# Square scratch of the attention row statistics, and ordering of the buffer shared by the attention residual and the token-shift difference, in a hand-synchronised AdaLN block kernel

A Trainium2 kernel in raw Bass, reviewed for correctness before it was run.

## The reference

~~~python
import numpy as np
import jax
import jax.numpy as jnp
def _softmax(x, axis=-1):
    return jax.nn.softmax(x, axis=axis)
def _gelu(x):
    return jax.nn.gelu(x, approximate=True)
def _silu(x):
    return jax.nn.silu(x)
def _sigmoid(x):
    return jax.nn.sigmoid(x)
def _layernorm(x, axis=-1, eps=1e-05):
    m = jnp.mean(x, axis=axis, keepdims=True)
    v = jnp.var(x, axis=axis, keepdims=True)
    return (x - m) / jnp.sqrt(v + eps)
def _scatter_add(tgt, idx, src, axis=0):
    return tgt.at[idx].add(src)
def _segment_sum(src, seg, n):
    return jax.ops.segment_sum(src, seg, n)
kernel_name = 'mk_adaln_d1_jaxref_r4_0bc225'
def setup_inputs(seed: int=0):
    np.random.seed(seed)
    _w = jnp.asarray
    def _L0_attn_setup():
        import jax, jax.numpy as jnp
        import numpy as np
        D_MODEL = 256
        N_HEAD = 8
        D_X = 64
        EPS = 1e-06
        key = jax.random.key(seed)
        ks = jax.random.split(key, 7)
        B, L = (4, 2048)
        x = jax.random.normal(ks[0], (B, L, D_MODEL), dtype=jnp.float32)
        s_qkv = 1.0 / np.sqrt(D_MODEL)
        w_qkv = jax.random.uniform(ks[1], (D_MODEL, 3 * N_HEAD * D_X), dtype=jnp.float32, minval=-s_qkv, maxval=s_qkv)
        b_qkv = jax.random.uniform(ks[2], (3 * N_HEAD * D_X,), dtype=jnp.float32, minval=-s_qkv, maxval=s_qkv)
        s_fc = 1.0 / np.sqrt(N_HEAD * D_X)
        w_fc = jax.random.uniform(ks[3], (N_HEAD * D_X, D_MODEL), dtype=jnp.float32, minval=-s_fc, maxval=s_fc)
        b_fc = jax.random.uniform(ks[4], (D_MODEL,), dtype=jnp.float32, minval=-s_fc, maxval=s_fc)
        gamma = jnp.ones((D_MODEL,), dtype=jnp.float32)
        beta = jnp.zeros((D_MODEL,), dtype=jnp.float32)
        return {'x': x, 'w_qkv': w_qkv, 'b_qkv': b_qkv, 'w_fc': w_fc, 'b_fc': b_fc, 'gamma': gamma, 'beta': beta}
    _L0_attn_in = _L0_attn_setup()
    def _L0_ffn_setup():
        import jax, jax.numpy as jnp
        import numpy as np
        DIM = 256
        def _reference_tuple_inner(x, W_r, W_k, W_v, mu_r, mu_k):
            B, T, C = x.shape
            x_prev = jnp.concatenate([jnp.zeros((B, 1, C), x.dtype), x[:, :-1, :]], axis=1)
            xr = mu_r * x + (1.0 - mu_r) * x_prev
            xk = mu_k * x + (1.0 - mu_k) * x_prev
            r = jax.nn.sigmoid(jnp.einsum('btc,dc->btd', xr, W_r))
            k = jnp.einsum('btc,dc->btd', xk, W_k)
            k_act = jnp.square(jax.nn.relu(k))
            out = r * jnp.einsum('btc,dc->btd', k_act, W_v)
            new_state = x[:, -1, :]
            return (out, new_state)
        key = jax.random.key(seed)
        ks = jax.random.split(key, 6)
        B, T, C = (8, 512, DIM)
        x = jax.random.normal(ks[0], (B, T, C), dtype=jnp.float32)
        s = 1.0 / np.sqrt(C)
        W_r = jax.random.uniform(ks[1], (C, C), jnp.float32, -s, s)
        W_k = jax.random.uniform(ks[2], (C, C), jnp.float32, -s, s)
        W_v = jax.random.uniform(ks[3], (C, C), jnp.float32, -s, s)
        mu_r = jax.random.uniform(ks[4], (C,), jnp.float32)
        mu_k = jax.random.uniform(ks[5], (C,), jnp.float32)
        return {'x': x, 'W_r': W_r, 'W_k': W_k, 'W_v': W_v, 'mu_r': mu_r, 'mu_k': mu_k}
    _L0_ffn_in = _L0_ffn_setup()
    _L0_c = _w((lambda *s: np.random.randn(*s).astype(np.float32) * 0.05)(8, 256))
    _L0_wmod = _w((lambda *s: np.random.randn(*s).astype(np.float32) * 0.05)(256, 6 * 256) * 256 ** (-0.5))
    _d = {'L0_attn_x': _L0_attn_in['x'], 'L0_attn_w_qkv': _L0_attn_in['w_qkv'], 'L0_attn_b_qkv': _L0_attn_in['b_qkv'], 'L0_attn_w_fc': _L0_attn_in['w_fc'], 'L0_attn_b_fc': _L0_attn_in['b_fc'], 'L0_attn_gamma': _L0_attn_in['gamma'], 'L0_attn_beta': _L0_attn_in['beta'], 'L0_ffn_W_r': _L0_ffn_in['W_r'], 'L0_ffn_W_k': _L0_ffn_in['W_k'], 'L0_ffn_W_v': _L0_ffn_in['W_v'], 'L0_ffn_mu_r': _L0_ffn_in['mu_r'], 'L0_ffn_mu_k': _L0_ffn_in['mu_k'], 'L0_c': _L0_c, 'L0_wmod': _L0_wmod}
    _x0 = _d['L0_attn_x']
    _d['L0_attn_x'] = jax.random.normal(jax.random.fold_in(jax.random.key(seed), 1), (8, 2048, 256), dtype=_x0.dtype)
    del _x0
    return _d
def reference(L0_attn_x, L0_attn_w_qkv, L0_attn_b_qkv, L0_attn_w_fc, L0_attn_b_fc, L0_attn_gamma, L0_attn_beta, L0_ffn_W_r, L0_ffn_W_k, L0_ffn_W_v, L0_ffn_mu_r, L0_ffn_mu_k, L0_c, L0_wmod):
    def _L0_attn_ref(x, w_qkv, b_qkv, w_fc, b_fc, gamma, beta):
        import jax, jax.numpy as jnp
        import numpy as np
        D_MODEL = 256
        N_HEAD = 8
        D_X = 64
        EPS = 1e-06
        B, L, D = x.shape
        H, dx = (N_HEAD, D_X)
        qkv = x @ w_qkv + b_qkv
        q, k, v = jnp.split(qkv, 3, axis=-1)
        q = q.reshape(B, L, H, dx).transpose(0, 2, 1, 3)
        k = k.reshape(B, L, H, dx).transpose(0, 2, 1, 3)
        v = v.reshape(B, L, H, dx).transpose(0, 2, 1, 3)
        scores = jnp.einsum('bhld,bhle->bhde', q, k) / jnp.sqrt(jnp.asarray(dx, x.dtype))
        attn = jax.nn.softmax(scores, axis=-1)
        out = jnp.einsum('bhld,bhde->bhle', v, attn)
        out = out.transpose(0, 2, 1, 3).reshape(B, L, H * dx)
        out = out @ w_fc + b_fc
        out = out + x
        mu = jnp.mean(out, axis=-1, keepdims=True)
        var = jnp.mean(jnp.square(out - mu), axis=-1, keepdims=True)
        out = (out - mu) * jax.lax.rsqrt(var + EPS) * gamma + beta
        return out
    def _L0_ffn_ref(x, W_r, W_k, W_v, mu_r, mu_k):
        import jax, jax.numpy as jnp
        import numpy as np
        DIM = 256
        def _reference_tuple_inner(x, W_r, W_k, W_v, mu_r, mu_k):
            B, T, C = x.shape
            x_prev = jnp.concatenate([jnp.zeros((B, 1, C), x.dtype), x[:, :-1, :]], axis=1)
            xr = mu_r * x + (1.0 - mu_r) * x_prev
            xk = mu_k * x + (1.0 - mu_k) * x_prev
            r = jax.nn.sigmoid(jnp.einsum('btc,dc->btd', xr, W_r))
            k = jnp.einsum('btc,dc->btd', xk, W_k)
            k_act = jnp.square(jax.nn.relu(k))
            out = r * jnp.einsum('btc,dc->btd', k_act, W_v)
            new_state = x[:, -1, :]
            return (out, new_state)
        return _reference_tuple_inner(x, W_r, W_k, W_v, mu_r, mu_k)[0]
    x = L0_attn_x
    mod = (_silu(L0_c) @ L0_wmod).reshape(L0_c.shape[0], 6, 1, -1)
    sa, ca, ga, sb, cb, gb = (mod[:, 0], mod[:, 1], mod[:, 2], mod[:, 3], mod[:, 4], mod[:, 5])
    ga = (2 * (ga >= 0) - 1) * jnp.maximum(jnp.abs(ga), 0.25)
    gb = (2 * (gb >= 0) - 1) * jnp.maximum(jnp.abs(gb), 0.25)
    h = _layernorm(x, axis=-1) * (1 + ca) + sa
    x = x + ga * _L0_attn_ref(h, L0_attn_w_qkv, L0_attn_b_qkv, L0_attn_w_fc, L0_attn_b_fc, L0_attn_gamma, L0_attn_beta)
    h = _layernorm(x, axis=-1) * (1 + cb) + sb
    x = x + gb * _L0_ffn_ref(h, L0_ffn_W_r, L0_ffn_W_k, L0_ffn_W_v, L0_ffn_mu_r, L0_ffn_mu_k)
    return x
_drawn_inputs = setup_inputs
def setup_inputs(seed=0):
    import zlib
    import numpy as np
    out = dict(_drawn_inputs(seed))
    spreads = {'L0_attn_gamma': (1.0, 0.2), 'L0_attn_beta': (0.0, 0.362)}
    factors = {'L0_attn_b_qkv': 5.515,
     'L0_attn_b_fc': 8.0,
     'L0_ffn_W_r': 8.0,
     'L0_ffn_W_k': 3.093,
     'L0_ffn_W_v': 2.83,
     'L0_ffn_mu_r': 8.0,
     'L0_ffn_mu_k': 5.086}
    for name, (base, spread) in spreads.items():
        noise = np.random.default_rng([zlib.crc32(name.encode()), seed]).standard_normal(out[name].shape)
        drawn = base * np.exp(spread * noise) if base else spread * noise
        out[name] = jnp.asarray(drawn.astype(out[name].dtype))
    for name, factor in factors.items():
        out[name] = (out[name] * factor).astype(out[name].dtype)
    return out
~~~

## The kernel before

This version failed with a data race:

~~~text
RaceCondition: Single-core race (core 0)
WRITE(sq_junk) without proper synchronization with prior op WRITE(sq_junk) which is Activation instruction #31, but this WRITE is only synchronized with Activation instructions through #30.
Prior Instruction I-750 : ACT Activation wait:S[att_done]>=R[Activation_tmp_747] out=[dt.float32@sq_junk_set:[[256, 128], [1, 256]], dt.float32@ssq_set:[[8, 128], [1, 1]]] in=[dt.float32@att0_set:[[512, 128], [1, 256]], 0, 0.0625, 0] func=ActivationFunctionType.Square 
Current Instruction I-751 : ACT Activation out=[dt.float32@sq_junk_set:[[256, 128], [1, 256]], dt.float32@ssq_set+1:[[8, 128], [1, 1]]] in=[dt.float32@att0_set+256:[[512, 128], [1, 256]], 0, 0.0625, 0] func=ActivationFunctionType.Square 
~~~

Parts that the change does not touch are left out, as marked.

~~~python
from contextlib import ExitStack
import concourse.bass as bass
from concourse import mybir
F32 = mybir.dt.float32
ALU = mybir.AluOpType
ACT = mybir.ActivationFunctionType
AX = mybir.AxisListType.X
P = 128
def adaln_block(nc, x, w_qkv, b_qkv, w_fc, b_fc, gamma, beta, w_r, w_k, w_v, mu_r, mu_k, c, wmod, out):
    B, L, D = x.shape
    HD = w_fc.shape[0]
    DX = 64
    H = HD // DX
    KD = D // P
    NP = H // 2
    CT = 512
    CH = L // CT
    NT = CT // P
    LAST = D - 1
    QK = 2 * HD
    SM_SCALE = float(DX) ** -0.5
    EPS_LN, EPS_ATT = 1e-5, 1e-6
    assert (KD, NP, NT, CH) == (2, 4, 4, 4)
    x_v = x.rearrange("b (j t p) d -> b j p t d", p=P, t=NT)
    out_v = out.rearrange("b (j t p) d -> b j p t d", p=P, t=NT)
    with ExitStack() as ctx:
        def sb(name, shape):
            return ctx.enter_context(nc.sbuf_tensor(name, shape, F32))
        def bank(name):
            return ctx.enter_context(nc.psum_tensor(name, [P, 512], F32))
        def sem(name):
            return ctx.enter_context(nc.semaphore(name))
        gram = bank("gram")
        tr = [bank(f"tr{h}") for h in range(KD)]
        att = [bank(f"att{q}") for q in range(2)]
        work = [bank(f"work{w}") for w in range(3)]
        ident = sb("ident", [P, P])
        ident_c = sb("ident_c", [P, KD, D])
        last_c = sb("last_c", [P, D])
        neg_half, half, quarter, eps_att = (sb(n, [P, NT]) for n in ("neg_half", "half", "quarter", "eps_att"))
        wqkv_sb = sb("wqkv_sb", [P, KD, 3 * HD])
        wqk_last = sb("wqk_last", [P, QK])
        bv_col = sb("bv_col", [P, NP])
        wfc_c = sb("wfc_c", [P, NP, D])
        w_ffn_t = sb("w_ffn_t", [P, 3, KD, D])
        mu_col = sb("mu_col", [P, 2, KD])
        wv_t = sb("wv_t", [P, NP, D])
        th_c = sb("th_c", [P, KD * B])
        silu_u = sb("silu_u", [P, KD * B])
        silu = sb("silu", [P, KD * B])
        mod_col = sb("mod_col", [P, 8, B])
        vb_col = sb("vb_col", [P, NP, B])
        col8 = sb("col8", [B, 2])
        fc_mean = sb("fc_mean", [P, NP])
        scratch = nc.dram_tensor("row_scratch", [B, 4 * D + QK + D], F32)
        rows = sb("rows", [P, 4, D])
        g_row = sb("g_row", [P, D])
        mod_now = sb("mod_now", [P, 4])
        wvf = sb("wvf", [P, KD, D])
        d_now = sb("d_now", [P, KD])
        neg_d = sb("neg_d", [P, 1])
        wqk_l = sb("wqk_l", [P, QK])
        wqk_aug = sb("wqk_aug", [P, KD, QK])
        wv_mod = sb("wv_mod", [P, NP, D])
        wv_aug = sb("wv_aug", [P, NP, D])
        res_d = sb("res_d", [P, KD, D])
        res = sb("res", [P, KD, D])
        g_sb = sb("g_sb", [P, KD, D])
        gq = sb("gq", [P, KD, HD])
        s_max = sb("s_max", [P, NP])
        s_dif = sb("s_dif", [P, NP, DX])
        s_exp = sb("s_exp", [P, NP, DX])
        s_sum = sb("s_sum", [P, NP])
        s_inv = sb("s_inv", [P, NP])
        attn = sb("attn", [P, NP, P])
        pv_t = sb("pv_t", [P, NP, D])
        m_sb = sb("m_sb", [P, KD, D])
        x_in = sb("x_in", [P, CH, NT, D])
        xb = sb("xb", [P, CH, NT, D])
        z = sb("z", [P, 2, NT, D])
        z_t = sb("z_t", [P, CH, KD, CT])
        st_a = sb("st_a", [P, CH, NT, 6])
        ag_a = sb("ag_a", [P, CH, 8, NT])
        sq_junk = sb("sq_junk", [P, D])
        ssq = sb("ssq", [P, 2, NT])
        ve_o = sb("ve_o", [P, 2, NT])
        rs_o = sb("rs_o", [P, 2, NT])
        t_buf = sb("t_buf", [P, NT, D])
        x2 = sb("x2", [P, CH, NT, D])
        st_2 = sb("st_2", [P, 2, NT, 6])
        ag_2 = sb("ag_2", [P, 2, 8, NT])
        z2 = sb("z2", [P, NT, D])
        h2t = sb("h2t", [P, KD, 1 + L])
        xk = sb("xk", [P, KD, CT])
        xr = sb("xr", [P, KD, CT])
        k_act = sb("k_act", [P, KD, CT])
        th_r = sb("th_r", [P, NT, D])
        y = sb("y", [P, 2, NT, D])
        dif = t_buf[:].rearrange("p t d -> p (t d)").rearrange("p (k n) -> p k n", k=KD)
        wmod_sb = x2[:, 0:3].rearrange("p j t d -> p (j t d)").rearrange("p (k n) -> p k n", k=KD)
        w_ffn = y[:].rearrange("p s t d -> p (s t d)")[:, 0:3 * KD * D].rearrange(
            "p (n k d) -> p n k d", n=3, k=KD)
        NR = 5 * D + QK
        room8 = xb[0:B].rearrange("p j t d -> p (j t d)")
        row8 = room8[:, 0:NR]
        tmp8 = room8[:, NR:NR + 4 * D].rearrange("p (n d) -> p n d", n=4)
        bqk8 = z2[0:B].rearrange("p t d -> p (t d)")
        c_sb, gamma8, beta8, bfc8 = (t_buf[0:B, n] for n in range(4))
        ident_ready = sem("ident_ready")
        const_ready = sem("const_ready")
        pool_step = sem("pool_step")
        c_loaded = sem("c_loaded")
        wmod_loaded = sem("wmod_loaded")
        wqkv_loaded = sem("wqkv_loaded")
        small_loaded = sem("small_loaded")
        wfc_loaded = sem("wfc_loaded")
        ffn_loaded = sem("ffn_loaded")
        c_turned = sem("c_turned")
        c_tanh = sem("c_tanh")
        silu_ready = sem("silu_ready")
        mod_done = sem("mod_done")
        mod_col_ready = sem("mod_col_ready")
        bias_done = sem("bias_done")
        row8_step = sem("row8_step")
        row8_ready = sem("row8_ready")
        vb_ready = sem("vb_ready")
        fc_step = sem("fc_step")
        fc_ready = sem("fc_ready")
        w_turned = sem("w_turned")
        w_copied = sem("w_copied")
        row8_stored = sem("row8_stored")
        rows_loaded = sem("rows_loaded")
        edge_loaded = sem("edge_loaded")
        now_ready = sem("now_ready")
        prep_step = sem("prep_step")
        qk_ready = sem("qk_ready")
        wv_step = sem("wv_step")
        wv_ready = sem("wv_ready")
        gram_done = sem("gram_done")
        g_ready = sem("g_ready")
        gq_done = sem("gq_done")
        gq_ready = sem("gq_ready")
        score_done = sem("score_done")
        sm_step = sem("sm_step")
        s_dif_ready = sem("s_dif_ready")
        exp_done = sem("exp_done")
        attn_ready = sem("attn_ready")
        pv_done = sem("pv_done")
        pv_ready = sem("pv_ready")
        m_done = sem("m_done")
        m_ready = sem("m_ready")
        x_loaded = [sem(f"x_loaded{j}") for j in range(CH)]
        st_a_done = sem("st_a_done")
        ag_a_step = sem("ag_a_step")
        rs_a_ready = sem("rs_a_ready")
        z_ready = sem("z_ready")
        z_turned = sem("z_turned")
        z_t_ready = sem("z_t_ready")
        xb_ready = sem("xb_ready")
        att_done = sem("att_done")
        ssq_ready = sem("ssq_ready")
        ve_o_done = sem("ve_o_done")
        rs_o_ready = sem("rs_o_ready")
        t_done = sem("t_done")
        x2_ready = sem("x2_ready")
        st_2_done = sem("st_2_done")
        ag_2_step = sem("ag_2_step")
        rs_2_ready = sem("rs_2_ready")
        z2_ready = sem("z2_ready")
        z2_turned = sem("z2_turned")
        h2_ready = sem("h2_ready")
        dif_done = sem("dif_done")
        xk_ready = sem("xk_ready")
        xr_ready = sem("xr_ready")
        k_done = sem("k_done")
        k_pos_ready = sem("k_pos_ready")
        k_act_ready = sem("k_act_ready")
        r_done = sem("r_done")
        th_ready = sem("th_ready")
        o_done = sem("o_done")
        ro_ready = sem("ro_ready")
        y_ready = sem("y_ready")
        y_stored = [sem(f"y_stored{s}") for s in range(2)]
        block = ctx.enter_context(nc.Block())
        @block.sync
        def _(sp):
            def load_x(b, j):
                sp.dma_start(x_in[:, j], x_v[b, j]).then_inc(x_loaded[j], 16)
            def load_rows(b):
                src = scratch[b, 0:4 * D].partition_broadcast(P)
                sp.dma_start(rows[:].rearrange("p r d -> p (r d)"), src).then_inc(rows_loaded, 16)
                sp.dma_start(wqk_aug[P - 1:P, KD - 1, :], scratch[b, 4 * D:4 * D + QK].unsqueeze(0)).then_inc(edge_loaded, 16)
                sp.dma_start(res[P - 1:P, KD - 1, :], scratch[b, 4 * D + QK:5 * D + QK].unsqueeze(0)).then_inc(edge_loaded, 16)
            def next_x(b, j):
# ... lines 195 to 284 left out
                                        ALU.add).then_inc(xb_ready, 1)
            def prep_wv(b):
                pool.wait_ge(rows_loaded, 16 * (b + 1))
                pool.wait_ge(m_ready, b)
                nc.gpsimd.tensor_tensor(wv_mod[:], wv_t[:], rows[:, 0].unsqueeze(1).to_broadcast([P, NP, D]),
                                        ALU.mult).then_inc(wv_step, 1)
                pool.wait_ge(wv_step, b + 1)
                nc.gpsimd.tensor_tensor(wv_aug[:, :, 0:LAST], wv_mod[:, :, 0:LAST],
                                        wv_mod[:, :, LAST:D].to_broadcast([P, NP, LAST]), ALU.subtract)
                nc.gpsimd.tensor_copy(wv_aug[:, :, LAST], vb_col[:, :, b]).then_inc(wv_ready, 1)
            def square_k(b, j):
                i = CH * b + j
                pool.wait_ge(k_pos_ready, 2 * i + 2)
                nc.gpsimd.tensor_tensor(k_act[:], k_act[:], k_act[:], ALU.mult).then_inc(k_act_ready, 1)
            def add_y(b, j):
                i, s = CH * b + j, j % 2
                pool.wait_ge(ro_ready, 2 * i + 2)
                nc.gpsimd.tensor_tensor(y[:, s], y[:, s], x2[:, j], ALU.add).then_inc(y_ready, 1)
            def row_steps(b, last):
                n = b + 1
                if not last:
                    rstd_a(n, 0)
                    rstd_a(n, 1)
                rstd_o(b, 0)
                if not last:
                    make_xb(n, 0)
                rstd_2(b, 0)
                if not last:
                    rstd_a(n, 2)
                    prep_wv(n)
                rstd_o(b, 1)
                if not last:
                    make_xb(n, 1)
                rstd_2(b, 1)
                if not last:
                    rstd_a(n, 3)
                square_k(b, 0)
                rstd_o(b, 2)
                if not last:
                    make_xb(n, 2)
                rstd_2(b, 2)
                add_y(b, 0)
                square_k(b, 1)
                rstd_o(b, 3)
                if not last:
                    make_xb(n, 3)
                rstd_2(b, 3)
                add_y(b, 1)
                square_k(b, 2)
                add_y(b, 2)
                square_k(b, 3)
                add_y(b, 3)
            build_constants()
            for j in range(CH):
                rstd_a(0, j)
            pool.wait_ge(w_copied, 5)
            pool.wait_ge(vb_ready, 1)
            prep_wv(0)
            for j in range(CH):
                make_xb(0, j, first=True)
            with pool.Fori(0, B - 1) as b:
                row_steps(b, False)
            row_steps(B - 1, True)
        @block.scalar
        def _(act):
            def load_weights():
                act.dma_start(wqkv_sb[:], w_qkv.rearrange("(k p) n -> p k n", p=P)).then_inc(wqkv_loaded, 16)
                act.dma_start(bqk8, b_qkv[0:QK].partition_broadcast(B)).then_inc(small_loaded, 16)
                act.dma_start(gamma8, gamma.partition_broadcast(B)).then_inc(small_loaded, 16)
                act.dma_start(beta8, beta.partition_broadcast(B)).then_inc(small_loaded, 16)
                act.dma_start(bfc8, b_fc.partition_broadcast(B)).then_inc(small_loaded, 16)
                act.dma_start(wqk_last[:], w_qkv[LAST, 0:QK].partition_broadcast(P)).then_inc(small_loaded, 16)
                with nc.allow_non_contiguous_dma(reason="three short vectors onto partitions"):
                    act.dma_start(bv_col[:], b_qkv[QK:3 * HD].rearrange("(n p) -> p n", p=P)).then_inc(small_loaded, 16)
                    act.dma_start(mu_col[:, 0], mu_r.rearrange("(k p) -> p k", p=P)).then_inc(small_loaded, 16)
                    act.dma_start(mu_col[:, 1], mu_k.rearrange("(k p) -> p k", p=P)).then_inc(small_loaded, 16)
                act.dma_start(wfc_c[:], w_fc.rearrange("(n p) d -> p n d", p=P)).then_inc(wfc_loaded, 16)
            def setup():
                act.wait_ge(c_turned, 1)
                nc.scalar.activation(th_c[:], work[0][:, 0:KD * B], ACT.Tanh, scale=0.5).then_inc(c_tanh, 1)
                for n, (dst, src) in enumerate([
                        (wv_t[:, 0:2], gram), (wv_t[:, 2:4], att[0]),
                        (w_ffn_t[:, 0], work[0]), (w_ffn_t[:, 1], work[1]), (w_ffn_t[:, 2], work[2])]):
                    act.wait_ge(w_turned, n + 1)
                    nc.scalar.activation(dst.rearrange("p a d -> p (a d)"), src[:], ACT.Copy).then_inc(w_copied, 1)
            def copy_z_t(b, j):
                i = CH * b + j
                for h in range(KD):
                    act.wait_ge(z_turned, 2 * i + h + 1)
                    nc.scalar.activation(z_t[:, j, h], tr[h][:], ACT.Copy).then_inc(z_t_ready, 1)
            def copy_gram(b):
                act.wait_ge(gram_done, b + 1)
                nc.scalar.activation(g_sb[:].rearrange("p k d -> p (k d)"), gram[:], ACT.Copy).then_inc(g_ready, 1)
            def copy_gq(b):
                for m in range(KD):
                    act.wait_ge(gq_done, 2 * b + m + 1)
                    nc.scalar.activation(gq[:, m], work[1 + m][:], ACT.Copy).then_inc(gq_ready, 1)
            def exps(b):
                act.wait_ge(s_dif_ready, b + 1)
                nc.scalar.activation(s_exp[:], s_dif[:], ACT.Exp, scale=SM_SCALE).then_inc(exp_done, 1)
            def copy_pv(b):
                for g in range(2):
                    act.wait_ge(pv_done, 2 * b + g + 1)
                    nc.scalar.activation(pv_t[:, 2 * g:2 * g + 2].rearrange("p n d -> p (n d)"), work[1 + g][:],
                                         ACT.Copy).then_inc(pv_ready, 1)
            def squares(b, j):
                i, s = CH * b + j, j % 2
                for t in range(NT):
                    if t % 2 == 0:
                        act.wait_ge(att_done, 2 * i + t // 2 + 1)
                    sq = nc.scalar.activation(sq_junk[:], att[t // 2][:, (t % 2) * D:(t % 2 + 1) * D], ACT.Square,
                                              scale=float(D) ** -0.5, accum_out=ssq[:, s, t:t + 1])
                sq.then_inc(ssq_ready, 1)
            def copy_h2(b, j):
                i = CH * b + j
                for h in range(KD):
                    act.wait_ge(z2_turned, 2 * i + h + 1)
                    nc.scalar.activation(h2t[:, h, 1 + j * CT:1 + (j + 1) * CT], tr[h][:], ACT.Identity,
                                         bias=mod_now[:, h:h + 1], scale=mod_now[:, 2 + h:3 + h]).then_inc(h2_ready, 1)
            def relu_k(b, j):
                i = CH * b + j
                for h in range(KD):
                    act.wait_ge(k_done, 2 * i + h + 1)
                    nc.scalar.activation(k_act[:, h], work[h][:], ACT.Relu).then_inc(k_pos_ready, 1)
            def tanh_r(b, j):
                i = CH * b + j
                for q in range(2):
                    act.wait_ge(r_done, 2 * i + q + 1)
                    nc.scalar.activation(th_r[:, 2 * q:2 * q + 2].rearrange("p t d -> p (t d)"), work[2 - 2 * q][:],
                                         ACT.Tanh, scale=0.5).then_inc(th_ready, 1)
            def row_steps(b, last):
                n = b + 1
                for j in range(CH):
                    squares(b, j)
                    if j:
                        copy_h2(b, j - 1)
                    if not last:
                        copy_z_t(n, j)
                        if j == CH - 1:
                            copy_gram(n)
                    if j:
                        relu_k(b, j - 1)
                        tanh_r(b, j - 1)
                if not last:
                    copy_gq(n)
                copy_h2(b, CH - 1)
                if not last:
                    exps(n)
                relu_k(b, CH - 1)
                tanh_r(b, CH - 1)
                if not last:
                    copy_pv(n)
            load_weights()
            setup()
            for j in range(CH):
                copy_z_t(0, j)
            copy_gram(0)
            copy_gq(0)
            exps(0)
            copy_pv(0)
            with act.Fori(0, B - 1) as b:
                row_steps(b, False)
            row_steps(B - 1, True)
        @block.vector
        def _(dve):
            def setup():
                dve.wait_ge(c_tanh, 1)
                nc.vector.scalar_tensor_tensor(silu_u[:], th_c[:], 1.0, work[0][:, 0:KD * B], ALU.add,
                                               ALU.mult).then_inc(row8_step, 1)
                dve.wait_ge(row8_step, 1)
                nc.vector.tensor_scalar(silu[:], silu_u[:], 0.5, None, ALU.mult).then_inc(silu_ready, 1)
                dve.wait_ge(mod_done, 1)
                flat = mod_col[:].rearrange("p m b -> p (m b)")
                w = KD * B
                for m, add in enumerate((0.0, 1.0, 0.0, 1.0)):
                    ins = nc.vector.tensor_scalar(flat[:, m * w:(m + 1) * w], att[0][:, m * w:(m + 1) * w], add, None, ALU.add)
                ins.then_inc(mod_col_ready, 1)
                dve.wait_ge(small_loaded, 16 * 8)
                nc.vector.tensor_scalar(row8[:, 0:D], work[0][0:B, D:2 * D], 1.0, None, ALU.add)
                steps = 1
                for n, src in enumerate((work[1][0:B, 0:D], work[2][0:B, D:2 * D])):
                    size, sign = tmp8[:, 2 * n], tmp8[:, 2 * n + 1]
                    nc.vector.tensor_scalar(sign, src, -1.0, None, ALU.mult).then_inc(row8_step, 1)
                    dve.wait_ge(row8_step, steps + 1)
                    nc.vector.tensor_tensor(size, sign, src, ALU.max).then_inc(row8_step, 1)
                    dve.wait_ge(row8_step, steps + 2)
                    nc.vector.tensor_scalar(sign, src, 0.0, 2.0, ALU.is_ge, ALU.mult).then_inc(row8_step, 1)
                    nc.vector.tensor_scalar(size, size, 0.25, None, ALU.max).then_inc(row8_step, 1)
                    dve.wait_ge(row8_step, steps + 4)
                    nc.vector.scalar_tensor_tensor(size, sign, -1.0, size, ALU.add, ALU.mult).then_inc(row8_step, 1)
                    dve.wait_ge(row8_step, steps + 5)
                    steps += 5
                nc.vector.tensor_tensor(row8[:, D:2 * D], tmp8[:, 0], gamma8, ALU.mult)
                nc.vector.tensor_tensor(row8[:, 2 * D:3 * D], tmp8[:, 0], beta8, ALU.mult)
                nc.vector.tensor_scalar(row8[:, 3 * D:4 * D], tmp8[:, 2], 0.5, None, ALU.mult)
                e = 4 * D + QK
                nc.vector.scalar_tensor_tensor(row8[:, e:e + D], work[0][0:B, 0:D], 0.0, bfc8, ALU.add, ALU.add,
                                               accum_out=col8[:, 0:1]).then_inc(row8_step, 1)
                dve.wait_ge(row8_step, steps + 1)
                nc.vector.tensor_scalar(col8[:, 1:2], col8[:, 0:1], 1.0 / D, None, ALU.mult).then_inc(row8_step, 1)
                dve.wait_ge(row8_step, steps + 2)
                nc.vector.tensor_scalar(row8[:, e:e + D], row8[:, e:e + D], col8[:, 1:2], None,
                                        ALU.subtract).then_inc(row8_step, 1)
                dve.wait_ge(bias_done, 1)
                for g in range(2):
                    ins = nc.vector.tensor_tensor(row8[:, 4 * D + g * HD:4 * D + (g + 1) * HD], tr[g][0:B, :],
                                                  bqk8[:, g * HD:(g + 1) * HD], ALU.add)
                ins.then_inc(row8_ready, 1)
                for p in range(NP):
                    ins = nc.vector.tensor_scalar(vb_col[:, p], att[1][:, p * B:(p + 1) * B], bv_col[:, p:p + 1], None, ALU.add)
                ins.then_inc(vb_ready, 1)
                dve.wait_ge(wfc_loaded, 16)
                nc.vector.tensor_reduce(fc_mean[:], wfc_c[:], AX, ALU.add).then_inc(fc_step, 1)
                dve.wait_ge(fc_step, 1)
                nc.vector.tensor_scalar(fc_mean[:], fc_mean[:], 1.0 / D, None, ALU.mult).then_inc(fc_step, 1)
                dve.wait_ge(fc_step, 2)
                for p in range(NP):
                    ins = nc.vector.tensor_scalar(wfc_c[:, p], wfc_c[:, p], fc_mean[:, p:p + 1], None, ALU.subtract)
                ins.then_inc(fc_ready, 1)
            def stats_a(b, j):
                i = CH * b + j
                dve.wait_ge(x_loaded[j], 16 * (b + 1))
                for t in range(NT):
                    ins = nc.vector.bn_stats(st_a[:, j, t], x_in[:, j, t])
                ins.then_inc(st_a_done, 1)
            def make_z(b, j, first=False):
                i = CH * b + j
                dve.wait_ge(rs_a_ready, i + 1)
                if not (first and j < 2):
                    dve.wait_ge(z_turned, 2 * (i - 2) + 2)
                for t in range(NT):
                    ins = nc.vector.tensor_scalar(z[:, j % 2, t, 0:LAST], x_in[:, j, t, 0:LAST], ag_a[:, j, 3, t:t + 1],
                                                  ag_a[:, j, 7, t:t + 1], ALU.subtract, ALU.mult)
                ins.then_inc(z_ready, 1)
            def make_x2(b, j):
                i, s = CH * b + j, j % 2
                dve.wait_ge(rs_o_ready, i + 1)
                for t in range(NT):
                    ins = nc.vector.scalar_tensor_tensor(t_buf[:, t], att[t // 2][:, (t % 2) * D:(t % 2 + 1) * D],
                                                         rs_o[:, s, t:t + 1], g_row[:], ALU.mult, ALU.mult)
                ins.then_inc(t_done, 1)
                dve.wait_ge(t_done, i + 1)
                dve.wait_ge(xb_ready, i + 1)
                nc.vector.tensor_tensor(x2[:, j], t_buf[:], xb[:, j], ALU.add).then_inc(x2_ready, 1)
            def stats_2(b, j):
                i, s = CH * b + j, j % 2
                dve.wait_ge(x2_ready, i + 1)
                for t in range(NT):
                    ins = nc.vector.bn_stats(st_2[:, s, t], x2[:, j, t])
                ins.then_inc(st_2_done, 1)
            def make_z2(b, j):
                i, s = CH * b + j, j % 2
                dve.wait_ge(rs_2_ready, i + 1)
                for t in range(NT):
                    ins = nc.vector.tensor_scalar(z2[:, t], x2[:, j, t], ag_2[:, s, 3, t:t + 1], ag_2[:, s, 7, t:t + 1],
                                                  ALU.subtract, ALU.mult)
                ins.then_inc(z2_ready, 1)
            def mix(b, j):
                i = CH * b + j
                dve.wait_ge(h2_ready, 2 * i + 2)
                prev = h2t[:, :, j * CT:(j + 1) * CT]
                nc.vector.tensor_tensor(dif, h2t[:, :, 1 + j * CT:1 + (j + 1) * CT], prev, ALU.subtract).then_inc(dif_done, 1)
                dve.wait_ge(dif_done, i + 1)
                for n, (dst, ready) in enumerate(((xk, xk_ready), (xr, xr_ready))):
                    for h in range(KD):
                        ins = nc.vector.scalar_tensor_tensor(dst[:, h], dif[:, h], mu_col[:, 1 - n, h:h + 1], prev[:, h],
                                                             ALU.mult, ALU.add)
                    ins.then_inc(ready, 1)
            def gate_o(b, j, banks):
                i, s = CH * b + j, j % 2
                dve.wait_ge(y_stored[s], 16 * (2 * b + j // 2))
                dve.wait_ge(th_ready, 2 * i + 2)
                for q in range(2):
                    dve.wait_ge(o_done, 2 * i + q + 1)
                    nc.vector.scalar_tensor_tensor(y[:, s, 2 * q:2 * q + 2].rearrange("p t d -> p (t d)"),
                                                   th_r[:, 2 * q:2 * q + 2].rearrange("p t d -> p (t d)"), 1.0,
                                                   work[banks[q]][:], ALU.add, ALU.mult).then_inc(ro_ready, 1)
            def take_rows(b):
                nc.vector.tensor_copy(g_row[:], rows[:, 1])
                nc.vector.tensor_copy(mod_now[:], mod_col[:, 4:8, b])
                nc.vector.tensor_tensor(wvf[:], w_ffn_t[:, 2], rows[:, 3].unsqueeze(1).to_broadcast([P, KD, D]),
                                        ALU.mult).then_inc(now_ready, 1)
                dve.wait_ge(now_ready, b + 1)
            def prep_qk(b):
                dve.wait_ge(rows_loaded, 16 * (b + 1))
                nc.vector.tensor_scalar(neg_d[:], rows[:, 0, LAST:D], -1.0, None, ALU.mult).then_inc(prep_step, 1)
                nc.vector.tensor_copy(d_now[:], mod_col[:, 2:4, b]).then_inc(prep_step, 1)
                dve.wait_ge(prep_step, 4 * b + 2)
                nc.vector.tensor_scalar(wqk_l[:], wqk_last[:], neg_d[:], None, ALU.mult).then_inc(prep_step, 1)
                for k in range(KD):
                    ins = nc.vector.tensor_scalar(res_d[:, k], ident_c[:, k], d_now[:, k:k + 1], None, ALU.mult)
                ins.then_inc(prep_step, 1)
                dve.wait_ge(prep_step, 4 * b + 4)
                for k in range(KD):
                    n = P if k < KD - 1 else P - 1
                    nc.vector.scalar_tensor_tensor(wqk_aug[0:n, k], wqkv_sb[0:n, k, 0:QK], d_now[0:n, k:k + 1],
                                                   wqk_l[0:n], ALU.mult, ALU.add)
                    ins = nc.vector.scalar_tensor_tensor(res[0:n, k], last_c[0:n], neg_d[0:n], res_d[0:n, k],
                                                         ALU.mult, ALU.add)
                ins.then_inc(qk_ready, 1)
            def softmax_dif(b):
                dve.wait_ge(score_done, b + 1)
                for g in range(2):
                    lo = g * DX
                    block = work[0][lo:lo + DX, :].rearrange("p (n e) -> p n e", n=NP)[:, :, lo:lo + DX]
                    nc.vector.tensor_reduce(s_max[lo:lo + DX], block, AX, ALU.max).then_inc(sm_step, 1)
                dve.wait_ge(sm_step, 4 * b + 2)
                for g in range(2):
                    lo = g * DX
                    block = work[0][lo:lo + DX, :].rearrange("p (n e) -> p n e", n=NP)[:, :, lo:lo + DX]
                    ins = nc.vector.tensor_tensor(s_dif[lo:lo + DX], block,
                                                  s_max[lo:lo + DX].unsqueeze(2).to_broadcast([DX, NP, DX]), ALU.subtract)
                ins.then_inc(s_dif_ready, 1)
            def softmax_norm(b):
                dve.wait_ge(exp_done, b + 1)
                nc.vector.tensor_reduce(s_sum[:], s_exp[:], AX, ALU.add).then_inc(sm_step, 1)
                dve.wait_ge(sm_step, 4 * b + 3)
                nc.vector.reciprocal(s_inv[:], s_sum[:]).then_inc(sm_step, 1)
                dve.wait_ge(sm_step, 4 * b + 4)
                for g in range(2):
                    lo = g * DX
                    ins = nc.vector.tensor_tensor(attn[lo:lo + DX, :, lo:lo + DX], s_exp[lo:lo + DX],
                                                  s_inv[lo:lo + DX].unsqueeze(2).to_broadcast([DX, NP, DX]), ALU.mult)
                ins.then_inc(attn_ready, 1)
            def make_m(b):
                dve.wait_ge(m_done, b + 1)
                dve.wait_ge(edge_loaded, 32 * (b + 1))
                nc.vector.tensor_tensor(m_sb[:].rearrange("p k d -> p (k d)"), work[2][:],
                                        res[:].rearrange("p k d -> p (k d)"), ALU.add).then_inc(m_ready, 1)
            def row_steps(b, last):
                n = b + 1
                take_rows(b)
                if not last:
                    stats_a(n, 0)
                    stats_a(n, 1)
                    make_z(n, 0)
                make_x2(b, 0)
                if not last:
                    make_z(n, 1)
                stats_2(b, 0)
                if not last:
                    stats_a(n, 2)
                make_z2(b, 0)
                if not last:
                    prep_qk(n)
                mix(b, 0)
                make_x2(b, 1)
# ... lines 632 to 678 left out
        def _(pe):
            mm = nc.tensor.matmul
            def setup():
# ... lines 682 to 692 left out
                for n, m in enumerate((0, 1, 2, 3, 6, 7, 8, 9)):
                    for k in range(KD):
                        ins = mm(att[0][:, n * B:(n + 1) * B], wmod_sb[:, k, m * P:(m + 1) * P], silu[:, k * B:(k + 1) * B],
                                 start=(k == 0), stop=(k == KD - 1))
                ins.then_inc(mod_done, 1)
# ... lines 698 to 703 left out
                for p in range(NP):
                    for k in range(KD):
                        ins = mm(att[1][:, p * B:(p + 1) * B], wqkv_sb[:, k, QK + p * P:QK + (p + 1) * P], mod_col[:, k, :],
                                 start=(k == 0), stop=(k == KD - 1))
                ins.then_inc(bias_done, 1)
                for g, dst in enumerate((gram, att[0])):
                    for n in range(2):
                        p = 2 * g + n
# ... lines 712 to 744 left out
            def attention(b, j):
# ... lines 746 to 749 left out
                for q in range(2):
                    for t in (2 * q, 2 * q + 1):
                        for k in range(KD):
                            ins = mm(att[q][:, (t % 2) * D:(t % 2 + 1) * D], z_t[:, j, k, t * P:(t + 1) * P], m_sb[:, k],
                                     start=(k == 0), stop=(k == KD - 1))
                    ins.then_inc(att_done, 1)
# ... lines 756 to 766 left out
            def ffn_in(b, j, last):
# ... lines 768 to 774 left out
                for dh in range(KD):
# ... lines 776 to 779 left out
                    ins.then_inc(k_done, 1)
                pe.wait_ge(xr_ready, i + 1)
                for q in range(2):
                    if q == 0:
# ... lines 784 to 878 left out
_INS = ['L0_attn_x', 'L0_attn_w_qkv', 'L0_attn_b_qkv', 'L0_attn_w_fc', 'L0_attn_b_fc', 'L0_attn_gamma', 'L0_attn_beta',
        'L0_ffn_W_r', 'L0_ffn_W_k', 'L0_ffn_W_v', 'L0_ffn_mu_r', 'L0_ffn_mu_k', 'L0_c', 'L0_wmod']
def kernel(**inputs):
    import numpy as _np
    import concourse.bacc as _bacc
    from concourse import mybir as _mybir
    from concourse.bass_utils import run_bass_kernel_spmd as _run
    nc = _bacc.Bacc("TRN2", target_bir_lowering=False, num_devices=1)
    arrays, args = {}, []
    for name in _INS:
        a = _np.ascontiguousarray(inputs[name])
        arrays[f"in_{name}_dram"] = a
        args.append(nc.dram_tensor(f"in_{name}_dram", a.shape, _mybir.dt.from_np(a.dtype), kind="ExternalInput").ap())
    shape = arrays["in_L0_attn_x_dram"].shape
    args.append(nc.dram_tensor("out_0_dram", shape, _mybir.dt.float32, kind="ExternalOutput").ap())
# ... lines 894 to 897 left out
~~~

## The change

The Scalar engine squares each centred attention tile only for its accumulated sum, so the elementwise result goes to a throwaway buffer. The change gives each of the four tiles of a chunk its own bfloat16 slot, so that consecutive ACTIVATEs no longer write the same bytes, at a cost of 1 KiB more per partition. It also makes `make_x2` wait for the previous chunk's `mix`, because `dif` is a view of `t_buf` and both are used on the Vector engine.

~~~diff
--- before.py
+++ after.py
@@ -80,9 +80,9 @@
         z = sb("z", [P, 2, NT, D])
         z_t = sb("z_t", [P, CH, KD, CT])
         st_a = sb("st_a", [P, CH, NT, 6])
         ag_a = sb("ag_a", [P, CH, 8, NT])
-        sq_junk = sb("sq_junk", [P, D])
+        sq_junk = ctx.enter_context(nc.sbuf_tensor("sq_junk", [P, NT, D], mybir.dt.bfloat16))
         ssq = sb("ssq", [P, 2, NT])
         ve_o = sb("ve_o", [P, 2, NT])
         rs_o = sb("rs_o", [P, 2, NT])
         t_buf = sb("t_buf", [P, NT, D])
@@ -391,9 +391,9 @@
                 i, s = CH * b + j, j % 2
                 for t in range(NT):
                     if t % 2 == 0:
                         act.wait_ge(att_done, 2 * i + t // 2 + 1)
-                    sq = nc.scalar.activation(sq_junk[:], att[t // 2][:, (t % 2) * D:(t % 2 + 1) * D], ACT.Square,
+                    sq = nc.scalar.activation(sq_junk[:, t], att[t // 2][:, (t % 2) * D:(t % 2 + 1) * D], ACT.Square,
                                               scale=float(D) ** -0.5, accum_out=ssq[:, s, t:t + 1])
                 sq.then_inc(ssq_ready, 1)
             def copy_h2(b, j):
                 i = CH * b + j
@@ -517,8 +517,9 @@
                                                   ag_a[:, j, 7, t:t + 1], ALU.subtract, ALU.mult)
                 ins.then_inc(z_ready, 1)
             def make_x2(b, j):
                 i, s = CH * b + j, j % 2
+                dve.wait_ge(xr_ready, i)
                 dve.wait_ge(rs_o_ready, i + 1)
                 for t in range(NT):
                     ins = nc.vector.scalar_tensor_tensor(t_buf[:, t], att[t // 2][:, (t % 2) * D:(t % 2 + 1) * D],
                                                          rs_o[:, s, t:t + 1], g_row[:], ALU.mult, ALU.mult)
~~~

## The check

The check is the build for the chip, then a run in the instruction-level simulator with its race detector on. The run must end, and the outputs must be finite and agree with the reference within bounds. The ways it can end:

A. it passes
B. a data race: two accesses to the same memory (SBUF, PSUM or DRAM) that nothing orders, a PSUM bank conflict among them
C. a semaphore race: a wait that different increments can meet, or an increment or clear that is not ordered with a wait and can change what the wait sees
D. deadlock or hang: instructions wait on each other for ever, whether the build finds the cycle, the simulator stops, or the run times out
E. NaN or inf turns up in an output or on the way
F. wrong values: finite, but they differ from the reference by more than the check allows
G. a read of memory that was never written or still holds another tile's data, or an access out of bounds
H. the build refuses the kernel: no space, an operand or instruction that the hardware rules do not allow, or a check of the builder such as low-precision accumulation
I. the chip stops the program with an error

## The review, before the run

**The reported race.** `squares` now writes `sq_junk[:, t]` for t = 0..3, so the four writes of a trip are disjoint. `ssq[:, s, t:t+1]` was disjoint already.

The slots repeat on the next trip. Slot 0 of chunk i+1 follows `act.wait_ge(att_done, 2 * i + t // 2 + 1)`, taken with the new i. The two `att` banks are single, so PE may refill them only after `make_x2` has read them (`t_done`). `make_x2` waits for `rs_o_ready`, which Pool derives from `ssq_ready`, and that increment sits on the t = 3 ACTIVATE. The detector counts "through #30", so reaching t = 3 covers t = 0..2. The PE and Pool waits in this chain are not shown, but the bank reuse and the use of `ssq` require them.

**The new wait.** `dif` aliases `t_buf`.
- `mix` increments `xr_ready` once, on its last instruction, after all four reads of `dif`. After `mix(b, j-1)` the count is 4b+j, which is the i that `make_x2(b, j)` waits for.
- For i = 0 the wait is trivially met.
- The wait needs `mix(b, j-1)` earlier in the Vector stream. `mix(b, 0)` then `make_x2(b, 1)` is visible. For j = 0, the previous row's `mix` calls belong to the previous call of `row_steps`. For j = 2 and 3 the order is not shown; the reverse order would hang. Pool's `rstd_2(b, 1)`, `square_k(b, 0)`, `rstd_o(b, 2)` fits the same pattern.
- In the other direction, `mix` overwrites `t_buf` after `stats_2` has waited for `x2_ready`.

**Other reuse checked.**
- `z2`: `mix(b, j-1)` waited for `h2_ready`, hence for `z2_turned`, before `make_z2(b, j)`.
- `xk`, `xr`: `copy_h2(b, j)` follows `relu_k` and `tanh_r` of j-1, which waited for `k_done` and `r_done`.
- `x2[:, j]`: `add_y` of the previous row precedes the `rstd_o` that releases `make_x2`.
- `y`: `16 * (2 * b + j // 2)` equals the earlier stores on that slot.
- `g_row`, `mod_now`, `wvf`: the previous row's `t_done`, `h2_ready` and `o_done` waits precede `take_rows`.
- `res`, `neg_d`, `d_now`: `make_x2(b, 0)` depends through attention on `m_ready`, and so on the earlier `prep_qk` and `make_m`.
- `z_t[:, j]`: `squares(b, j)` waited for both `att_done` increments before `copy_z_t(n, j)`.
- `prep_step` and `sm_step` each rise by 4 per row, matching waits 4b+2 to 4b+4.

**Space.** The listed tensors sum to about 209,600 bytes per partition with the new `sq_junk` (2,048 bytes), plus a few hundred for padding. The Trainium skill's SBUF page gives about 208 KiB usable, which is 212,992 bytes. It fits with roughly 3 KB left.

**Dtype.** Only the discarded output is bfloat16, and it lands in SBUF. The sum stays in the float32 `ssq`; the Trainium skill's activation-table page says the accumulator adds float32 results. Even if rounded squares were summed, 256 roundings would average to about 1e-4 relative. A low-precision check should look at the accumulator's dtype.

**PSUM.** `attention` closes each column group before starting the next in its bank, so `start=(k == 0)` loses nothing. ACT finishes with `att` before Vector reads it.

**Least trust.** The earlier run stopped at the first pair of squares, so the FFN half and the rest of the row loop have not been run under the detector. Their PE waits on `work`, `tr` and `gram` are hidden. The gram accumulation may hold two column groups open in one bank, which needs care with `start`. A remaining same-engine or bank race there is the likeliest failure. The visible waits are consistently careful, and every visible reuse closes.

Chances: A 0.63, B 0.17, C 0.02, D 0.06, E 0.01, F 0.05, G 0.02, H 0.03, I 0.01

Forecast: A

## The result

The version passed the check.

## Why

The earlier run decides the main place. It stopped on two consecutive `Square` ACTIVATEs that both wrote `sq_junk`. The tool text ties them to adjacent columns of one statistic: `ssq_set` and `ssq_set+1`, fed from `att0_set` and `att0_set+256`. They are t = 0 and t = 1 of one `squares` call. The second carried no wait, and the detector did not accept program order on one engine as ordering.

The change gives each t its own bytes with `sq_junk[:, t]`, so the four writes of a trip no longer overlap. `ssq[:, s, t:t + 1]` was already disjoint.

A slot returns on the next trip. Its write follows `act.wait_ge(att_done, 2 * i + t // 2 + 1)`. PE may refill `att` only after Vector has read it. `make_x2` reads it after `rs_o_ready`, and Pool computes `rs_o` from `ssq`, whose `ssq_ready` increment rides on t = 3. The PE and Pool waits are in lines left out, so that chain is inferred. The pass agrees with it.

Two slots indexed `t % 2` would have been a natural slip. The writes of t = 0 and t = 2 would then share bytes, and the wait between them is for PE's second bank, which says nothing about the ACTIVATE of t = 0. By the same rule the detector should have stopped there (not run).

The second place is `t_buf`, which `dif` views. On Vector, `mix(b, j-1)` reads `dif` and a later `make_x2(b, j)` overwrites it. `dve.wait_ge(rs_o_ready, i + 1)` does not cover this. On ACT, `squares(b, j)` comes before `copy_h2(b, j - 1)`, so `rs_o_ready` can be reached before that `mix` has even been released by `h2_ready`.

The new `dve.wait_ge(xr_ready, i)` closes the gap. `xr_ready` rises once per chunk, on the last of the four reads of `dif`, so i increments mean that every earlier `mix` has finished. No run shown has the new `sq_junk` without this wait, so whether the detector would have stopped there is not run.

The number also matters.
- With `i + 1`, Vector would stand at `make_x2(b, 0)`, ahead of the `mix(b, 0)` that supplies the increment in the same stream, and would hang at the first chunk (not run).
- With `xk_ready`, the two reads for `xr` would stay open (not run).

In the opposite direction, `mix` rewrites the bytes only after `stats_2` has waited for `x2_ready`.

The bfloat16 type touches only the discarded squares. `ssq` remains float32, and the values passed. The buffer costs 2,048 bytes per partition, and the listed tensors come to 209,580 bytes. A float32 buffer of the same shape would add 2,048 more, 211,628 in all, so the narrower type buys room. Whether the wider one would have fitted with padding is not run.

The evidence does not isolate the two edits, and the hidden Pool and PE streams are vouched for only by the pass.

## On a chip

The pass covers one simulated run with the race detector on, while the Trainium skill's PSUM page says that two engines meeting in one bank and quadrant on the chip raise an error and can return wrong data, so any gap left in the hand-written ordering around `att` and `work` could show there in that way. That those waits suffice on silicon, and how close the chip's `Tanh` and `Exp` tables come to the simulator's, rests on nothing shown.

## The review in hindsight

The forecast was right. The deciding step was to check both edits for reuse rather than only for the reported pair. The review counted `xr_ready` as 4b+j against the wait for i. It also followed a `sq_junk` slot to the next trip through `att_done`, `t_done`, `rs_o_ready` and `ssq_ready`, and said which links were not shown. Its space sum and its point that only the discarded output is bfloat16 also hold.

One step was thin. The review showed that the new wait could be met but not why it was needed. The visible ACT order, `squares(b, j)` before `copy_h2(b, j - 1)`, shows that `rs_o_ready` cannot stand in for it.

Its largest doubt, a further race in streams not yet run under the detector, was fair: the earlier run had stopped at the first reported pair, and much of PE and Pool is left out.

## What to carry to other kernels

When a race detector rejects two writes of one engine to a scratch buffer, give each write between two real synchronisations its own slot, then find what orders a slot's return on the next trip. A wait on another engine between two of the writes does not by itself order them. After such a fix, look for other same-engine reuse, views of one buffer under two names above all, and wait on the increment of the last reader with a count that the stream has already supplied.
